# A change to a kernel

A Trainium2 kernel in raw Bass. Each change is traced through the code before it is run; then its result is given, and at the end why.

## The inputs

From the reference program:

~~~python
kernel_name = 'mk_lm_tower_d1_tok_ids512_r4_524c9d'
~~~

The reference program's inputs, by name, type and shape:

~~~text
x: int32 [128, 128]
L0_tok_emb: float32 [8000, 128]
L0_tok_pos_enc: float32 [1026, 128]
L0_tok_Wq: float32 [4, 128, 128]
L0_tok_bq: float32 [4, 128]
L0_tok_Wk: float32 [4, 128, 128]
L0_tok_bk: float32 [4, 128]
L0_tok_Wv: float32 [4, 128, 128]
L0_tok_bv: float32 [4, 128]
L0_tok_Wo: float32 [4, 128, 128]
L0_tok_bo: float32 [4, 128]
L0_tok_ln1_g: float32 [4, 128]
L0_tok_ln1_b: float32 [4, 128]
L0_tok_W1: float32 [4, 128, 512]
L0_tok_b1: float32 [4, 512]
L0_tok_W2: float32 [4, 512, 128]
L0_tok_b2: float32 [4, 128]
L0_tok_ln2_g: float32 [4, 128]
L0_tok_ln2_b: float32 [4, 128]
L0_attn_Wq: float32 [128, 64]
L0_attn_Wk: float32 [128, 64]
L0_attn_Wv: float32 [128, 128]
L0_attn_Wg: float32 [128, 128]
L0_attn_Wgk1: float32 [128, 16]
L0_attn_Wgk2: float32 [16, 64]
L0_attn_bgk2: float32 [64]
L0_attn_Wo: float32 [128, 128]
L0_ffn_switch_w: float32 [16, 128]
L0_ffn_switch_b: float32 [16]
L0_ffn_expert_w: float32 [16, 128, 128]
L0_ffn_expert_b: float32 [16, 128]
~~~

## The kernel

This version passes the check below. Parts that the changes do not touch are left out, as marked.

~~~python
from contextlib import ExitStack
import concourse.bass as bass
from concourse import mybir
F32 = mybir.dt.float32
BF16 = mybir.dt.bfloat16
I32 = mybir.dt.int32
U32 = mybir.dt.uint32
ALU = mybir.AluOpType
ACT = mybir.ActivationFunctionType
AX_X = mybir.AxisListType.X
P = 128
D = 128
LAYERS = 4
HEAD = 16
DFF = 512
FB = DFF // P
S = 128
SEQS = 4
TILE = SEQS * S
STREAMS = 2
GH = 4
GK = 16
GV = 32
HALF = S // 2
E = 16
ROW = D + 4
CHUNKS = 10
SLOTS = CHUNKS * P
FAR = 1.0e6
LAG = 4
VEC = ["bq", "bk", "bv", "bo", "ln1_g", "ln1_b", "b2", "ln2_g", "ln2_b", "b1_0", "b1_1", "b1_2", "b1_3"]
NV = len(VEC)
STAGES = ["embed"]
# ... lines 34 to 36 left out
def stage_order():
    for i in range(len(STAGES) + LAG):
        if i < len(STAGES):
            yield 0, STAGES[i]
        if i >= LAG:
            yield 1, STAGES[i - LAG]
def build(nc, tok, emb, pos, wq, wk, wv, wo, w1, w2, vec, gq, gk, gv, gg, gk1_t, gk2, gb, go, go_t, sw, sb, ew, eb, out):
    VOCAB = emb.shape[0]
    B = tok.shape[1] - STREAMS * SEQS
    N = B * S
    TILES = B // SEQS
    PAIRS = TILES // STREAMS
    CAP = int(1.2 * N / E)
    assert CAP <= SLOTS and E * SLOTS < FAR and N < FAR
    with ExitStack() as ctx:
        def sbuf(name, shape, dt=F32):
            return ctx.enter_context(nc.sbuf_tensor(name, shape, dt))
        def sem(name):
            return ctx.enter_context(nc.semaphore(name))
        slots_dram = nc.dram_tensor("slot_rows", (E * SLOTS, ROW), F32, kind="Internal").ap()
# ... lines 57 to 75 left out
        zcol = sbuf("zcol", [P, 6, LAYERS])
        zb1 = sbuf("zb1", [P, LAYERS, FB])
# ... lines 78 to 81 left out
        wqs = sbuf("wqs", [P, LAYERS, D])
        wks = sbuf("wks", [P, LAYERS, D])
        wvs = sbuf("wvs", [P, LAYERS, D])
# ... lines 85 to 108 left out
        def per_stream(name, shape, dt=F32):
            return [sbuf(f"{name}{s}", shape, dt) for s in range(STREAMS)]
# ... lines 111 to 116 left out
        eq = per_stream("eq", [P, TILE])
        ek = per_stream("ek", [P, TILE])
        qf = per_stream("qf", [P, TILE])
        kf = per_stream("kf", [P, TILE])
# ... lines 121 to 123 left out
        cx = per_stream("cx", [P, TILE])
        sq = per_stream("sq", [P, TILE])
        rs = per_stream("rs", [P, TILE])
        n1 = per_stream("n1", [P, TILE])
        hid = per_stream("hid", [P, FB, TILE])
        hT = per_stream("hT", [P, TILE])
        row = per_stream("row", [P, SEQS, ROW])
# ... lines 131 to 151 left out
        before = sbuf("before", [P, STREAMS * SEQS + 1, E])
        banks = [[ctx.enter_context(nc.psum_tensor(f"bank{s}{i}", [P, 512], F32)) for i in range(4)]
                 for s in range(STREAMS)]
        mn, lsp, G, dG, dX, eQ, eK, eX = eq, ek, t, u, rs, qf, kf, kv
        Q, K0, K1, V, gl, sg, gsil = cx, sq, n1, eq, ek, x, x
        load_w = sem("load_w")
        const = sem("const")
# ... lines 159 to 163 left out
        def each(name):
            return [sem(f"{name}{s}") for s in range(STREAMS)]
# ... lines 166 to 170 left out
        x0 = each("x0")
        s_qkv = each("s_qkv")
        s_exp = each("s_exp")
        s_min = each("s_min")
        s_elu = each("s_elu")
        s_kv = each("s_kv")
        s_sum = each("s_sum")
        s_tu = each("s_tu")
        s_rcp = each("s_rcp")
        s_cx = each("s_cx")
        s_z = each("s_z")
        s_sq = each("s_sq")
        s_var = each("s_var")
        s_rs = each("s_rs")
        s_y = each("s_y")
        s_h = each("s_h")
        s_relu = each("s_relu")
        g_hT = each("g_hT")
        g_proj = each("g_proj")
        g_act = each("g_act")
        g_dve = each("g_dve")
        g_pool = each("g_pool")
        g_score = each("g_score")
        g_mask = each("g_mask")
        g_o = each("g_o")
        g_h2 = each("g_h2")
        r_act = each("r_act")
        r_dve = each("r_dve")
        r_cnt = each("r_cnt")
        row_out = each("row_out")
        plain_out = each("plain_out")
        f_in = [sem("f_in0"), sem("f_in1")]
# ... lines 203 to 220 left out
        R_BEF = STREAMS * SEQS + 1
        ftr = banks[0]
        fyb = banks[1]
        xfT = [t[0], u[0], cx[0], sq[0]]
        zero_col = sbuf("zero_col", [P, 1])
        xin = [sbuf("xin0", [P, CHUNKS, ROW]), sbuf("xin1", [P, CHUNKS, ROW])]
        xfn = [eq[0], ek[0], qf[0], kf[0]]
        idp = [sbuf("idp0", [P, CHUNKS], U32), sbuf("idp1", [P, CHUNKS], U32)]
        yo = [sbuf("yo0", [P, CHUNKS, D]), sbuf("yo1", [P, CHUNKS, D])]
        NG_ACT = 13
        NG_DVE = 11
        NG_POOL = 2
        R_ACT = 8
        R_DVE = 19
        WLOADS = 24
        block = ctx.enter_context(nc.Block())
        PER_Y = 2 * LAYERS + 1
        def slot_rows(e):
            return slots_dram[bass.ds(e * SLOTS, SLOTS), :].rearrange("(p c) r -> p c r", p=P)
        alone = {e: sem(f"alone_{e}") for e in ("pool", "dve")}
        def wait_alone(eng, s, value):
            eng.wait_ge(s, value)
            eng.sem_inc(alone["pool" if eng.engine == nc.gpsimd.engine else "dve"], 1)
        @block.sync
        def _(sp):
            loads = [
                (vecs[:], vec), (posT[:], pos), (wqs[:], wq.rearrange("l i o -> i l o")),
                (wks[:], wk.rearrange("l i o -> i l o")), (wvs[:], wv.rearrange("l i o -> i l o")),
                (wos[:], wo.rearrange("l i o -> i l o")), (w1s[:], w1.rearrange("l i o -> i l o")),
# ... lines 250 to 269 left out
            def store_plain(it, s):
                sp.wait_ge(r_act[s], it * R_ACT + R_ACT)
                sp.dma_start(out_tile(it, s), plain[s][:]).then_inc(plain_out[s], 16)
            def out_tile(it, s):
                return out[bass.ds(it * (STREAMS * TILE) + s * TILE, TILE), :].rearrange("(q p) d -> p q d", p=P)
# ... lines 275 to 305 left out
        def _(pe):
# ... lines 307 to 310 left out
            for l in range(LAYERS):
                v = vecs[:, l * NV:(l + 1) * NV]
                if l > 0:
                    beta = vecs[:, (l - 1) * NV + VEC.index("ln2_b"):(l - 1) * NV + VEC.index("ln2_b") + 1]
                else:
                    beta = zero_col[:]
                for i, w in enumerate((wqs, wks, wvs)):
                    pe.matmul(b0[:, 3 * l + i:3 * l + i + 1], w[:, l, :], beta, start=True, stop=True)
                pe.matmul(b0[:, 16 + l:17 + l], centre[:], work[:, l, 0:1], start=True, stop=True)
                pe.matmul(b0[:, 20 + l:21 + l], centre[:], work[:, l, 1:2], start=True, stop=True)
                g = VEC.index("ln1_b")
                for j in range(FB):
                    pe.matmul(b0[:, 32 + FB * l + j:33 + FB * l + j], w1s[:, l, j * P:(j + 1) * P], v[:, g:g + 1],
                              start=True, stop=True)
            pe.matmul(b0[:, 24:25], centre[:],
                      vecs[:, (LAYERS - 1) * NV + VEC.index("ln2_b"):(LAYERS - 1) * NV + VEC.index("ln2_b") + 1],
                      start=True, stop=True)
            pe.matmul(b1_[:, 0:P], gk1s[:], gk2s[:], start=True, stop=True)
            pe.matmul(b2_[:, 0:E], centre[:], sws[:], start=True, stop=True).then_inc(prep_pe, 1)
            pe.wait_ge(prep_dve, 2)
            pe.matmul(b3[:, 0:E], goT[:], csw[:], start=True, stop=True).then_inc(prep_pe, 1)
            pe.wait_ge(ready, 1)
            def embed(it, s):
                b = banks[s][0]
                pe.wait_ge(rows_in[s], it * (16 * SEQS) + 16 * SEQS)
                for q in range(SEQS):
                    mm = pe.transpose(b[:, q * S:(q + 1) * S], rows[s][:, q, :], ident[:])
                mm.then_inc(embT[s], 1)
            def qkv(it, s, l):
                if l == 0:
                    pe.wait_ge(x0[s], it + 1)
                else:
                    pe.wait_ge(s_y[s], it * PER_Y + 2 * l)
                for i, w in enumerate((wqs, wks, wvs)):
                    pe.matmul(banks[s][i][:], w[:, l, :], x[s][:], start=True, stop=True).then_inc(s_qkv[s], 1)
            def sums(it, s, l):
                pe.wait_ge(s_elu[s], it * (2 * LAYERS) + 2 * l + 2)
                pe.matmul(banks[s][3][:], head_sum[:], kf[s][:], start=True, stop=True).then_inc(s_sum[s], 1)
                pe.wait_ge(s_kv[s], it * LAYERS + l + 1)
                pe.matmul(banks[s][1][:], head_sum[:], kv[s][:], start=True, stop=True).then_inc(s_sum[s], 1)
            def mix(it, s, l):
                pe.matmul(banks[s][0][:], res1[:, l, :], x[s][:], start=True, stop=False)
                pe.wait_ge(s_cx[s], it * LAYERS + l + 1)
                pe.matmul(banks[s][0][:], wos[:, l, :], cx[s][:], start=False, stop=True).then_inc(s_z[s], 1)
            def var(it, s, n, b):
                pe.wait_ge(s_sq[s], it * PER_Y + n + 1)
                pe.matmul(banks[s][b][:], mean_all[:], sq[s][:], start=True, stop=True).then_inc(s_var[s], 1)
            def up(it, s, l):
                pe.wait_ge(s_y[s], it * PER_Y + 2 * l + 1)
                for j, b in enumerate((3, 1, 2, 0)):
                    pe.matmul(banks[s][b][:], w1s[:, l, j * P:(j + 1) * P], n1[s][:], start=True, stop=True) \
                        .then_inc(s_h[s], 1)
            def down(it, s, l):
                for j in range(FB):
                    pe.wait_ge(s_relu[s], it * (FB * LAYERS) + FB * l + j + 1)
                    if j == 0:
                        pe.matmul(banks[s][3][:], res2[:, l, :], n1[s][:], start=True, stop=False)
                    mm = pe.matmul(banks[s][3][:], w2s[:, l, j, :], hid[s][:, j, :], start=False, stop=j == FB - 1)
                mm.then_inc(s_z[s], 1)
            def centre_(it, s):
                pe.wait_ge(s_y[s], it * PER_Y + 2 * LAYERS)
                pe.matmul(banks[s][0][:], res3[:], x[s][:], start=True, stop=True).then_inc(s_z[s], 1)
            def gates(it, s):
                pe.wait_ge(s_y[s], it * PER_Y + PER_Y)
                for b, w in enumerate((gates_w, gqs, gks, ggs)):
                    pe.matmul(banks[s][b][:], w[:], hid[s][:, 0, :], start=True, stop=True).then_inc(g_proj[s], 1)
            def values(it, s):
                pe.wait_ge(g_act[s], it * NG_ACT + 1)
                pe.wait_ge(g_dve[s], it * NG_DVE + 1)
                for q in range(SEQS):
                    mm = pe.matmul(banks[s][0][:, q * S:(q + 1) * S], hid[s][:, 0, q * S:(q + 1) * S], gvs[:],
                                   start=True, stop=True)
                mm.then_inc(g_proj[s], 1)
            def scores(it, s):
                pe.wait_ge(g_dve[s], it * NG_DVE + 10)
                pe.wait_ge(g_pool[s], it * NG_POOL + 1)
                pe.wait_ge(g_act[s], it * NG_ACT + 7)
                for h in range(GH):
                    r = slice(32 * h, 32 * h + 32)
                    for q in range(SEQS):
                        for half, K in enumerate((K0, K1)):
                            c = q * S + half * HALF
                            mm = pe.matmul(banks[s][h][:, c:c + HALF], K[s][r, q * S:(q + 1) * S],
                                           Q[s][r, c:c + HALF], start=True, stop=True)
                    mm.then_inc(g_score[s], 1)
            def outs(it, s):
                for h in range(GH):
                    pe.wait_ge(g_mask[s], it * GH + h + 1)
                    for q in range(SEQS):
                        mm = pe.matmul(banks[s][0][32 * h:32 * h + 32, q * S:(q + 1) * S],
                                       V[s][:, q * S + 32 * h:q * S + 32 * h + 32],
                                       hid[s][:, h, q * S:(q + 1) * S], start=True, stop=True)
                mm.then_inc(g_o[s], 1)
            def ovar(it, s):
                pe.wait_ge(g_act[s], it * NG_ACT + 11)
                pe.matmul(banks[s][1][:], mean_v[:], sq[s][:], start=True, stop=True).then_inc(g_o[s], 1)
            def project(it, s):
                pe.wait_ge(g_hT[s], it + 1)
                pe.wait_ge(g_pool[s], it * NG_POOL + 2)
                for q in range(SEQS):
                    c = slice(q * S, (q + 1) * S)
                    pe.matmul(banks[s][2][:, c], cx[s][:, c], gos[:], start=True, stop=False)
                    pe.matmul(banks[s][2][:, c], hT[s][:, c], ident[:], start=False, stop=True)
                for q in range(SEQS):
                    c = slice(q * S, (q + 1) * S)
                    pe.matmul(banks[s][3][:, q * E:(q + 1) * E], cx[s][:, c], gocsw[:], start=True, stop=False)
                    mm = pe.matmul(banks[s][3][:, q * E:(q + 1) * E], hT[s][:, c], csw[:], start=False, stop=True)
                mm.then_inc(g_h2[s], 1)
            def route(it, s):
                pe.wait_ge(r_dve[s], it * R_DVE + 11)
                o = ohb[s][:].rearrange("p q e -> p (q e)")
                pe.matmul(banks[s][1][:, 0:SEQS * E], tri[:], o, start=True, stop=True)
                pe.matmul(banks[s][1][:, SEQS * E:2 * SEQS * E], ones_b[:], o, start=True, stop=True) \
                    .then_inc(r_cnt[s], 1)
            with pe.Fori(0, PAIRS) as it:
                for s, name in stage_order():
# ... lines 427 to 444 left out
                    elif name == "route":
                        route(it, s)
                    elif name[0] == "qkv":
                        qkv(it, s, name[1])
                    elif name[0] == "sums":
                        sums(it, s, name[1])
                    elif name[0] == "mix":
                        mix(it, s, name[1])
                    elif name[0] == "var1":
                        var(it, s, 2 * name[1], 2)
                    elif name[0] == "up":
                        up(it, s, name[1])
                    elif name[0] == "down":
                        down(it, s, name[1])
                    elif name[0] == "var2":
                        var(it, s, 2 * name[1] + 1, 1)
            def expert_chunk(e, c, cc):
                pe.wait_ge(f_xf, e * CHUNKS + c + 1)
                pe.transpose(ftr[cc % 4][:, 0:P], xfn[cc % 4][:, 0:P], ident[:]).then_inc(f_tr, 1)
            def expert_product(e, c, cc):
                pe.wait_ge(f_xT, e * CHUNKS + c + 1)
                pe.wait_ge(f_o, e * CHUNKS + c + 1)
                o = fyb[cc % 4][:, 0:P]
                pe.matmul(o, xfT[cc % 4][:, 0:P], ews[:, bass.ds(e, 1), :].rearrange("p a d -> p (a d)"),
                          start=True, stop=False)
                pe.matmul(o, ones_r[:], ebs[0:1, bass.ds(e, 1), :].rearrange("p a d -> p (a d)"),
                          start=False, stop=True).then_inc(f_y, 1)
            with pe.Fori(0, E // 2) as e2:
                for i in range(2 * CHUNKS + 1):
                    if i < 2 * CHUNKS:
                        expert_chunk(e2 * 2 + i // CHUNKS, i % CHUNKS, i)
                    if i >= 1:
                        expert_product(e2 * 2 + (i - 1) // CHUNKS, (i - 1) % CHUNKS, i - 1)
        @block.scalar
        def _(act):
            act.preload_act_table_set("natural_log_exp_and_others")
            act.wait_ge(ready, 1)
            def qkv(it, s, l):
                act.wait_ge(s_qkv[s], it * (3 * LAYERS) + 3 * l + 1)
                act.activation(eq[s][:], banks[s][0][:], ACT.Exp, bias=zcol[:, 0, l:l + 1]).then_inc(s_exp[s], 1)
                act.wait_ge(s_qkv[s], it * (3 * LAYERS) + 3 * l + 2)
                act.activation(ek[s][:], banks[s][1][:], ACT.Exp, bias=zcol[:, 2, l:l + 1]).then_inc(s_exp[s], 1)
            def sums(it, s, l):
                act.wait_ge(s_tu[s], it * (2 * LAYERS) + 2 * l + 1)
                act.activation(t[s][:], t[s][:], ACT.Ln, bias=eps_attn[:]).then_inc(s_rcp[s], 1)
                act.wait_ge(s_rcp[s], it * (2 * LAYERS) + 2 * l + 1)
                act.activation(t[s][:], t[s][:], ACT.Exp, scale=-1.0).then_inc(s_rcp[s], 1)
            def square(it, s, n, b, shift):
                act.wait_ge(s_z[s], it * PER_Y + n + 1)
                act.activation(sq[s][:], banks[s][b][:], ACT.Square, bias=shift).then_inc(s_sq[s], 1)
            def deviation(it, s, n, b, eps):
                act.wait_ge(s_var[s], it * PER_Y + n + 1)
                act.activation(rs[s][:], banks[s][b][:], ACT.Ln, bias=eps[:]).then_inc(s_rs[s], 1)
                act.wait_ge(s_rs[s], it * (2 * PER_Y) + 2 * n + 1)
                act.activation(rs[s][:], rs[s][:], ACT.Exp, scale=-0.5).then_inc(s_rs[s], 1)
            def gates(it, s):
                act.wait_ge(g_proj[s], it * 5 + 1)
                act.activation(lsp[s][:], banks[s][0][:], ACT.Abs, bias=gbs[:]).then_inc(g_act[s], 1)
                act.wait_ge(g_act[s], it * NG_ACT + 1)
                act.activation(lsp[s][:], lsp[s][:], ACT.Exp, scale=-1.0).then_inc(g_act[s], 1)
                act.wait_ge(g_act[s], it * NG_ACT + 2)
                act.activation(lsp[s][:], lsp[s][:], ACT.Ln, bias=one_c[:]).then_inc(g_act[s], 1)
                act.wait_ge(g_dve[s], it * NG_DVE + 2)
                act.activation(hid[s][:, 1, :], hid[s][:, 2, :], ACT.Exp, scale=-1.0).then_inc(g_act[s], 1)
                act.wait_ge(g_act[s], it * NG_ACT + 4)
                act.activation(hid[s][:, 1, :], hid[s][:, 1, :], ACT.Ln, bias=one_c[:]).then_inc(g_act[s], 1)
                act.wait_ge(g_act[s], it * NG_ACT + 5)
                act.activation(hid[s][:, 1, :], hid[s][:, 1, :], ACT.Exp, scale=-1.0).then_inc(g_act[s], 1)
            def values(it, s):
                act.wait_ge(g_proj[s], it * 5 + 5)
                act.wait_ge(g_dve[s], it * NG_DVE + 3)
                act.activation(V[s][:], banks[s][0][:], ACT.Copy).then_inc(g_act[s], 1)
            def decay(it, s):
                act.wait_ge(g_dve[s], it * NG_DVE + 5)
                act.activation(eQ[s][:], dG[s][:], ACT.Exp, scale=1.0 / 16).then_inc(g_act[s], 1)
                act.activation(eK[s][:], dG[s][:], ACT.Exp, scale=-1.0 / 16).then_inc(g_act[s], 1)
                act.wait_ge(g_dve[s], it * NG_DVE + 6)
                act.activation(eX[s][:, 0:SEQS * HALF], dX[s][:, 0:SEQS * HALF], ACT.Exp, scale=1.0 / 16) \
                    .then_inc(g_act[s], 1)
            def outs(it, s):
                act.wait_ge(g_o[s], it * 2 + 1)
                act.activation(sq[s][:], banks[s][0][:], ACT.Square).then_inc(g_act[s], 1)
            def ovar(it, s):
                act.wait_ge(g_o[s], it * 2 + 2)
                act.activation(rs[s][:], banks[s][1][:], ACT.Ln, bias=eps_norm[:]).then_inc(g_act[s], 1)
                act.wait_ge(g_act[s], it * NG_ACT + 12)
                act.activation(rs[s][:], rs[s][:], ACT.Exp, scale=-0.5).then_inc(g_act[s], 1)
            def project(it, s):
                act.wait_ge(g_h2[s], it + 1)
                act.wait_ge(row_free[s], it + 1)
                act.activation(row[s][:, :, 0:D], banks[s][2][:].rearrange("p (q d) -> p q d", q=SEQS), ACT.Copy) \
                    .then_inc(r_act[s], 1)
            def stats(it, s):
                act.wait_ge(r_dve[s], it * R_DVE + 2)
                act.activation(lnv[s][:], mv[s][:, :, 1], ACT.Ln, bias=eps_norm[:]).then_inc(r_act[s], 1)
                act.wait_ge(r_act[s], it * R_ACT + 2)
                act.activation(row[s][:, :, D + 1], lnv[s][:], ACT.Exp, scale=-0.5).then_inc(r_act[s], 1)
            def route(it, s):
                act.wait_ge(r_dve[s], it * R_DVE + 6)
                act.activation(ex[s][:], lgm[s][:], ACT.Exp).then_inc(r_act[s], 1)
            def slots(it, s):
                act.wait_ge(r_dve[s], it * R_DVE + 17)
                act.wait_ge(plain_free[s], it + 1)
                for q in range(SEQS):
                    act.activation(plain[s][:, q, :], row[s][:, q, 0:D], ACT.Identity, bias=sc3[s][:, q:q + 1],
                                   scale=sc2[s][:, q:q + 1]).then_inc(r_act[s], 1)
            with act.Fori(0, PAIRS) as it:
                for s, name in stage_order():
# ... lines 553 to 567 left out
                        project(it, s)
                    elif name == "stats":
                        stats(it, s)
                    elif name == "route":
                        route(it, s)
                    elif name == "slots":
                        slots(it, s)
                    elif name[0] == "qkv":
                        qkv(it, s, name[1])
                    elif name[0] == "sums":
                        sums(it, s, name[1])
                    elif name[0] == "mix":
                        square(it, s, 2 * name[1], 0, zmix[:, name[1]:name[1] + 1])
                    elif name[0] == "var1":
                        deviation(it, s, 2 * name[1], 2, eps_tower)
                    elif name[0] == "down":
                        square(it, s, 2 * name[1] + 1, 3, zdown[:, name[1]:name[1] + 1])
                    elif name[0] == "var2":
                        deviation(it, s, 2 * name[1] + 1, 1, eps_tower)
            with act.Fori(0, E // 2) as e2:
                for i in range(2 * CHUNKS):
                    act.wait_ge(f_tr, e2 * (2 * CHUNKS) + i + 1)
                    act.activation(xfT[i % 4][:, 0:P], ftr[i % 4][:, 0:P], ACT.Copy).then_inc(f_xT, 1)
        @block.vector
        def _(dve):
            dve.memset(zero_col[:], 0.0).then_inc(const, 1)
            dve.wait_ge(load_w, 16 * WLOADS)
            dve.wait_ge(const, 5)
            def col(l, name):
                i = l * NV + VEC.index(name)
                return vecs[:, i:i + 1]
            for l in range(LAYERS):
                beta = col(l - 1, "ln2_b") if l else zero_col[:]
                dve.tensor_tensor(work[:, l, 0:1], col(l, "bo"), beta, ALU.add)
                last = dve.tensor_tensor(work[:, l, 1:2], col(l, "b2"), col(l, "ln1_b"), ALU.add)
# ... lines 603 to 605 left out
            for l in range(LAYERS):
                wm.append((wos[:, l, :], k))
                k += 1
                for j in range(FB):
                    wm.append((w2s[:, l, j, :], k))
                    k += 1
# ... lines 612 to 617 left out
            dve.wait_ge(prep_v, 1)
            dve.tensor_scalar(wmean[:, 0:k - GH], wmean[:, 0:k - GH], 1.0 / D, None, ALU.mult)
            dve.tensor_scalar(wmean[:, k - GH:k], wmean[:, k - GH:k], 1.0 / GV, None, ALU.mult).then_inc(prep_v, 1)
            dve.wait_ge(prep_v, 2)
            for w, i in wm:
                last = dve.tensor_scalar(w, w, wmean[:, i:i + 1], None, ALU.subtract)
            dve.wait_ge(prep_pe, 1)
            b0, b1_, b2_, b3 = banks[0]
            dve.tensor_copy(gates_w[:], b1_[:, 0:P])
            dve.tensor_copy(csw[:], b2_[:, 0:E]).then_inc(prep_dve, 1)
            for l in range(LAYERS):
                for i, name in enumerate(("bq", "bk")):
                    dve.tensor_tensor(zcol[:, 2 * i, l:l + 1], b0[:, 3 * l + i:3 * l + i + 1], col(l, name), ALU.add)
                dve.tensor_tensor(zcol[:, 4, l:l + 1], b0[:, 3 * l + 2:3 * l + 3], col(l, "bv"), ALU.add)
                for j in range(FB):
                    dve.tensor_tensor(zb1[:, l, j:j + 1], b0[:, 32 + FB * l + j:33 + FB * l + j], col(l, f"b1_{j}"),
                                      ALU.add)
            dve.tensor_copy(zmix[:], b0[:, 16:16 + LAYERS])
# ... lines 636 to 638 left out
            for i in range(2):
                dve.tensor_scalar(zcol[:, 2 * i + 1, :], zcol[:, 2 * i, :], 1.0, None, ALU.add)
            for l in range(LAYERS):
                if l:
                    g = col(l - 1, "ln2_g")
                    for w in (wqs, wks, wvs):
                        dve.tensor_scalar(w[:, l, :], w[:, l, :], g, None, ALU.mult)
                    dve.tensor_scalar(res1[:, l, :], centre[:], g, None, ALU.mult)
                else:
                    dve.tensor_copy(res1[:, l, :], centre[:])
                g = col(l, "ln1_g")
                dve.tensor_scalar(w1s[:, l, :], w1s[:, l, :], g, None, ALU.mult)
                dve.tensor_scalar(res2[:, l, :], centre[:], g, None, ALU.mult)
            dve.tensor_scalar(res3[:], centre[:], col(LAYERS - 1, "ln2_g"), None, ALU.mult)
            dve.memset(before[:, 0, :], 0.0)
            dve.wait_ge(prep_pe, 2)
            dve.tensor_copy(gocsw[:], b3[:, 0:E]).then_inc(prep_v, 1)
            dve.wait_ge(prep_v, 4)
            def token_rows(it, s):
                n = it * 3
                dve.wait_ge(ids_in[s], it * 16 + 16)
                dve.tensor_scalar(idf[s][:], ids[s][:], 0.0, float(VOCAB), ALU.is_lt, ALU.mult).then_inc(idx_step[s], 1)
                dve.tensor_copy(idn[s][:], ids[s][:]).then_inc(idx_step[s], 1)
                dve.wait_ge(idx_step[s], n + 2)
                dve.tensor_tensor(idf[s][:], idf[s][:], idn[s][:], ALU.add).then_inc(idx_step[s], 1)
                dve.wait_ge(idx_step[s], n + 3)
                dve.tensor_scalar(idx[s][:], idf[s][:], 0.0, float(VOCAB - 1), ALU.max, ALU.min) \
                    .then_inc(idx_done[s], 1)
            for s in range(STREAMS):
                token_rows(0, s)
            dve.memset(void_col[:], 0.0).then_inc(ready, 1)
            def embed(it, s):
                dve.wait_ge(embT[s], it + 1)
                dve.scalar_tensor_tensor(out=x[s][:].rearrange("p (q t) -> p q t", q=SEQS),
                                         in0=banks[s][0][:].rearrange("p (q t) -> p q t", q=SEQS), scalar=D ** 0.5,
                                         in1=posT[:].unsqueeze(1).to_broadcast([P, SEQS, S]),
                                         op0=ALU.mult, op1=ALU.add).then_inc(x0[s], 1)
            def qkv(it, s, l):
                for i, (e, f, b) in enumerate(((eq, qf, 0), (ek, kf, 1))):
                    dve.wait_ge(s_min[s], it * (2 * LAYERS) + 2 * l + i + 1)
                    dve.scalar_tensor_tensor(out=f[s][:], in0=banks[s][b][:], scalar=zcol[:, 3 * i, l:l + 1],
                                             in1=e[s][:], op0=ALU.add, op1=ALU.max).then_inc(s_elu[s], 1)
                dve.wait_ge(s_qkv[s], it * (3 * LAYERS) + 3 * l + 3)
                dve.wait_ge(s_elu[s], it * (2 * LAYERS) + 2 * l + 2)
                dve.scalar_tensor_tensor(out=kv[s][:], in0=banks[s][2][:], scalar=zcol[:, 4, l:l + 1], in1=kf[s][:],
                                         op0=ALU.add, op1=ALU.mult).then_inc(s_kv[s], 1)
            def sums(it, s, l):
                dve.wait_ge(s_sum[s], it * (2 * LAYERS) + 2 * l + 1)
                dve.scalar_tensor_tensor(out=t[s][:], in0=qf[s][:], scalar=1.0, in1=banks[s][3][:],
                                         op0=ALU.add, op1=ALU.mult).then_inc(s_tu[s], 1)
                dve.wait_ge(s_sum[s], it * (2 * LAYERS) + 2 * l + 2)
                dve.scalar_tensor_tensor(out=u[s][:], in0=qf[s][:], scalar=1.0, in1=banks[s][1][:],
                                         op0=ALU.add, op1=ALU.mult).then_inc(s_tu[s], 1)
            def normed(it, s, n, b, shift, dst):
                dve.wait_ge(s_rs[s], it * (2 * PER_Y) + 2 * n + 2)
                dve.scalar_tensor_tensor(out=dst, in0=banks[s][b][:], scalar=shift, in1=rs[s][:],
                                         op0=ALU.add, op1=ALU.mult).then_inc(s_y[s], 1)
            def up(it, s, l):
                for j, b in enumerate((3, 1, 2, 0)):
                    dve.wait_ge(s_h[s], it * (FB * LAYERS) + FB * l + j + 1)
                    dve.tensor_scalar(hid[s][:, j, :], banks[s][b][:], zb1[:, l, j:j + 1], 0.0, ALU.add, ALU.max) \
                        .then_inc(s_relu[s], 1)
            def gates(it, s):
                dve.wait_ge(g_proj[s], it * 5 + 1)
                dve.wait_ge(g_act[s], it * NG_ACT + 1)
                dve.tensor_scalar(mn[s][:], banks[s][0][:], gbs[:], 0.0, ALU.add, ALU.min).then_inc(g_dve[s], 1)
                dve.wait_ge(g_proj[s], it * 5 + 4)
                dve.tensor_scalar(hid[s][:, 2, :], banks[s][3][:], -40.0, None, ALU.max).then_inc(g_dve[s], 1)
                dve.wait_ge(g_act[s], it * NG_ACT + 3)
                dve.wait_ge(g_dve[s], it * NG_DVE + 1)
                dve.tensor_tensor(lsp[s][:], mn[s][:], lsp[s][:], ALU.subtract).then_inc(g_dve[s], 1)
                dve.wait_ge(g_dve[s], it * NG_DVE + 3)
                dve.tensor_tensor_scan(G[s][:], restart[:].rearrange("p q t -> p (q t)"), lsp[s][:], 0.0,
                                       ALU.mult, ALU.add).then_inc(g_dve[s], 1)
            def decay(it, s):
                dve.wait_ge(g_dve[s], it * NG_DVE + 4)
                g4 = G[s][:].rearrange("p (q f t) -> p q f t", q=SEQS, f=2)
# ... lines 716 to 736 left out
                dve.wait_ge(g_hT[s], it + 1)
                dve.tensor_tensor(gsil[s][:], banks[s][3][:], hid[s][:, 1, :], ALU.mult).then_inc(g_dve[s], 1)
            def scores(it, s):
                dve.wait_ge(g_score[s], it * GH + 1)
                for h in range(GH):
                    dve.wait_ge(g_score[s], it * GH + h + 1)
                    dve.tensor_tensor(hid[s][:, h, :].rearrange("p (q t) -> p q t", q=SEQS),
                                      banks[s][h][:].rearrange("p (q t) -> p q t", q=SEQS),
                                      causal[:].unsqueeze(1).to_broadcast([P, SEQS, S]), ALU.mult) \
                        .then_inc(g_mask[s], 1)
            def ovar(it, s):
                dve.wait_ge(g_act[s], it * NG_ACT + 13)
                dve.tensor_tensor(u[s][:], banks[s][0][:], rs[s][:], ALU.mult).then_inc(g_dve[s], 1)
            def project(it, s):
                n = it * R_DVE
                dve.wait_ge(r_act[s], it * R_ACT + 1)
                for q in range(SEQS):
                    last = dve.bn_stats(st[s][:, q, :], row[s][:, q, 0:D])
                last.then_inc(r_dve[s], 1)
                wait_alone(dve, r_dve[s], n + 1)
                for q in range(SEQS):
                    last = dve.bn_aggr(mv[s][:, q, :], st[s][:, q, :])
                last.then_inc(r_dve[s], 1)
            def bc(a, n=E):
                return a.unsqueeze(2).to_broadcast([P, SEQS, n])
            def stats(it, s):
# ... lines 763 to 769 left out
                dve.wait_ge(r_dve[s], n + 4)
                dve.tensor_reduce(mx[s][:], lg[s][:], AX_X, ALU.max).then_inc(r_dve[s], 1)
                dve.wait_ge(r_dve[s], n + 5)
                dve.tensor_tensor(lgm[s][:], lg[s][:], bc(mx[s][:]), ALU.subtract).then_inc(r_dve[s], 1)
# ... lines 774 to 776 left out
                dve.wait_ge(r_dve[s], n + 8)
                dve.tensor_reduce(m2[s][:], cand[s][:], AX_X, ALU.max).then_inc(r_dve[s], 1)
                dve.wait_ge(r_dve[s], n + 9)
                dve.tensor_tensor(oh[s][:], rank[:], bc(m2[s][:]), ALU.is_equal).then_inc(r_dve[s], 1)
                dve.tensor_tensor(ohb[s][:], rank[:], bc(m2[s][:]), ALU.is_equal).then_inc(r_dve[s], 1)
            def route(it, s):
# ... lines 783 to 790 left out
                dve.wait_ge(r_dve[s], n + 14)
                dve.tensor_scalar(sc2[s][:], sc1[s][:], 1.0, None, ALU.add).then_inc(r_dve[s], 1)
                dve.scalar_tensor_tensor(out=sc3[s][:], in0=sc1[s][:], scalar=-1.0, in1=mv[s][:, :, 0],
                                         op0=ALU.mult, op1=ALU.mult).then_inc(r_dve[s], 1)
# ... lines 795 to 859 left out
            def row_number(e, b):
                dve.tensor_copy(idp[b][:], xin[b][:, :, D + 3]).then_inc(f_id, 1)
            def norm_chunk(e2, i):
                b, c = i // CHUNKS, i % CHUNKS
                if c == 0:
                    dve.wait_ge(f_in[b], e2 * 16 + 16)
                    dve.wait_ge(f_free[b], e2 + 1)
                    row_number(e2, b)
                if i >= 4:
                    dve.wait_ge(f_tr, e2 * (2 * CHUNKS) + i - 3)
                dve.tensor_scalar(xfn[i % 4][:, 0:D], xin[b][:, c, 0:D], xin[b][:, c, D:D + 1],
                                  xin[b][:, c, D + 1:D + 2], ALU.subtract, ALU.mult).then_inc(f_xf, 1)
            def finish_chunk(e2, i):
                b, c = i // CHUNKS, i % CHUNKS
                dve.wait_ge(f_y, e2 * (2 * CHUNKS) + i + 1)
                dve.scalar_tensor_tensor(out=yo[b][:, c, :], in0=fyb[i % 4][:, 0:D], scalar=xin[b][:, c, D + 2:D + 3],
                                         in1=xin[b][:, c, 0:D], op0=ALU.mult, op1=ALU.add).then_inc(f_o, 1)
# ... lines 877 to 883 left out
        def _(pool):
# ... lines 885 to 912 left out
            pool.wait_ge(pool_step, 9)
            pool.tensor_scalar(mean_v[:], mean_v[:], 1.0 / GV, None, ALU.mult).then_inc(const, 1)
            pool.tensor_copy(rank[:], rank_i[:])
            pool.tensor_copy(token_no[:], token_i[:]).then_inc(const, 1)
            pool.tensor_tensor(centre[:], ident[:], mean_all[:], ALU.subtract).then_inc(const, 1)
            def gather(it, s):
                wait_alone(pool, idx_done[s], it + 1)
                for q in range(SEQS):
                    pool.indirect_dma_start(rows[s][:, q, :], None, emb, bass.IndirectOffsetOnAxis(
                        ap=idx[s][:, q:q + 1], axis=0), bounds_check=VOCAB - 1, oob_is_err=False) \
                        .then_inc(rows_in[s], 16)
            for s in range(STREAMS):
                gather(0, s)
                pool.sem_inc(row_free[s], 1)
                pool.sem_inc(plain_free[s], 1)
            for b in range(2):
                pool.sem_inc(f_free[b], 1)
            pool.sem_inc(f_o, 4)
            pool.wait_ge(void_out, 16 * E)
            pool.wait_ge(ready, 1)
            def qkv(it, s, l):
                for i, e in enumerate((eq, ek)):
                    wait_alone(pool, s_exp[s], it * (2 * LAYERS) + 2 * l + i + 1)
                    if i == 0:
                        pool.tensor_scalar(e[s][:], e[s][:], 1.0, -1.0, ALU.min, ALU.add).then_inc(s_min[s], 1)
                    else:
                        pool.tensor_scalar(e[s][:], e[s][:], 1.0, None, ALU.min).then_inc(s_min[s], 1)
            def sums(it, s, l):
                pool.wait_ge(s_rcp[s], it * (2 * LAYERS) + 2 * l + 2)
                pool.wait_ge(s_tu[s], it * (2 * LAYERS) + 2 * l + 2)
                pool.tensor_tensor(cx[s][:], u[s][:], t[s][:], ALU.mult).then_inc(s_cx[s], 1)
            def centre_(it, s):
                i = (LAYERS - 1) * NV
                g, b = i + VEC.index("ln2_g"), i + VEC.index("ln2_b")
                wait_alone(pool, s_y[s], it * PER_Y + 2 * LAYERS)
                pool.tensor_scalar(hT[s][:], x[s][:], vecs[:, g:g + 1], vecs[:, b:b + 1], ALU.mult, ALU.add) \
                    .then_inc(g_hT[s], 1)
            def decay(it, s):
                wait_alone(pool, g_dve[s], it * NG_DVE + 8)
                k = [a[s][:].rearrange("p (q f t) -> p q f t", q=SEQS, f=2)[:, :, 1, :] for a in (K1, K0)]
                pool.tensor_copy(k[0], k[1]).then_inc(g_pool[s], 1)
            def ovar(it, s):
                pool.wait_ge(g_dve[s], it * NG_DVE + 11)
                pool.tensor_tensor(cx[s][:], u[s][:], gsil[s][:], ALU.mult).then_inc(g_pool[s], 1)
            def scatter(it, s):
                pool.wait_ge(r_slot[s], it * 7 + 7)
                wait_alone(pool, r_dve[s], it * R_DVE + 19)
                for q in range(SEQS):
                    pool.indirect_dma_start(slots_dram, bass.IndirectOffsetOnAxis(ap=slot[s][:, q:q + 1], axis=0),
                                            row[s][:, q, :], None, bounds_check=E * SLOTS - 1, oob_is_err=False) \
                        .then_inc(row_out[s], 16)
            with pool.Fori(0, PAIRS) as it:
                for s, name in stage_order():
                    if name == ("up", 0):
                        pool.wait_ge(embT[s], it + 1)
                        gather(it + 1, s)
                    elif name == "centre":
                        centre_(it, s)
                    elif name == "decay":
                        decay(it, s)
                    elif name == "ovar":
                        ovar(it, s)
                    elif name == "slots":
                        scatter(it, s)
                    elif name[0] == "qkv":
                        qkv(it, s, name[1])
                    elif name[0] == "sums":
                        sums(it, s, name[1])
            for s in range(STREAMS):
                pool.wait_ge(rows_in[s], 16 * SEQS * (PAIRS + 1))
                pool.wait_ge(plain_out[s], 16 * PAIRS)
            with pool.Fori(0, E // 2) as e2:
                for b in range(2):
                    for c in range(CHUNKS):
                        wait_alone(pool, f_o, e2 * (2 * CHUNKS) + b * CHUNKS + c + 5)
                        pool.indirect_dma_start(out, bass.IndirectOffsetOnAxis(ap=idp[b][:, c:c + 1], axis=0),
                                                yo[b][:, c, :], None, bounds_check=N - 1, oob_is_err=False) \
                            .then_inc(f_out[b], 16)
_VECS = {"bq": "L0_tok_bq", "bk": "L0_tok_bk", "bv": "L0_tok_bv", "bo": "L0_tok_bo", "ln1_g": "L0_tok_ln1_g",
         "ln1_b": "L0_tok_ln1_b", "b2": "L0_tok_b2", "ln2_g": "L0_tok_ln2_g", "ln2_b": "L0_tok_ln2_b"}
def kernel(**inputs):
    import numpy as np
    import concourse.bacc as bacc
# ... lines 996 to 999 left out
    for l in range(LAYERS):
        for name in VEC:
            if name in _VECS:
                columns.append(a[_VECS[name]][l])
            else:
                j = int(name[-1])
                columns.append(a["L0_tok_b1"][l, j * P:(j + 1) * P])
# ... lines 1007 to 1021 left out
    for name, v in ins:
        v = np.ascontiguousarray(v)
        arrays[f"in_{name}"] = v
        args.append(nc.dram_tensor(f"in_{name}", v.shape, mybir.dt.from_np(v.dtype), kind="ExternalInput").ap())
    b = a["x"].shape[0]
    args.append(nc.dram_tensor("out_rows", (b * S, D), F32, kind="ExternalOutput").ap())
# ... lines 1028 to 1031 left out
~~~

## The check

Each version is built for the chip and then run in the instruction-level simulator with its race detector on. The run must end, and the outputs must be finite and agree with the reference within bounds. A version can fail by a data race, a semaphore race, a deadlock, NaN or inf, wrong values, a read of memory that it has not written, or a refusal by the build. The simulator fills memory that was never written with NaN and refuses most reads of bytes that still belong to an earlier tile.

## Change 1, to the kernel above

~~~diff
--- before.py
+++ after.py
@@ -184,7 +184,7 @@
         s_rs = each("s_rs")
         s_y = each("s_y")
         s_h = each("s_h")
-        s_relu = each("s_relu")
+        s_relu = [each("s_relu_act"), each("s_relu_dve")]
         g_hT = each("g_hT")
         g_proj = each("g_proj")
         g_act = each("g_act")
@@ -341,10 +341,10 @@
                     pe.wait_ge(x0[s], it + 1)
                 else:
                     pe.wait_ge(s_y[s], it * PER_Y + 2 * l)
-                for i, w in enumerate((wqs, wks, wvs)):
-                    pe.matmul(banks[s][i][:], w[:, l, :], x[s][:], start=True, stop=True).then_inc(s_qkv[s], 1)
+                for b, w in ((1, wks), (0, wqs), (2, wvs)):
+                    pe.matmul(banks[s][b][:], w[:, l, :], x[s][:], start=True, stop=True).then_inc(s_qkv[s], 1)
             def sums(it, s, l):
-                pe.wait_ge(s_elu[s], it * (2 * LAYERS) + 2 * l + 2)
+                pe.wait_ge(s_elu[s], it * (2 * LAYERS) + 2 * l + 1)
                 pe.matmul(banks[s][3][:], head_sum[:], kf[s][:], start=True, stop=True).then_inc(s_sum[s], 1)
                 pe.wait_ge(s_kv[s], it * LAYERS + l + 1)
                 pe.matmul(banks[s][1][:], head_sum[:], kv[s][:], start=True, stop=True).then_inc(s_sum[s], 1)
@@ -362,7 +362,7 @@
                         .then_inc(s_h[s], 1)
             def down(it, s, l):
                 for j in range(FB):
-                    pe.wait_ge(s_relu[s], it * (FB * LAYERS) + FB * l + j + 1)
+                    pe.wait_ge(s_relu[j % 2][s], it * (FB // 2 * LAYERS) + FB // 2 * l + j // 2 + 1)
                     if j == 0:
                         pe.matmul(banks[s][3][:], res2[:, l, :], n1[s][:], start=True, stop=False)
                     mm = pe.matmul(banks[s][3][:], w2s[:, l, j, :], hid[s][:, j, :], start=False, stop=j == FB - 1)
@@ -481,14 +481,19 @@
             act.wait_ge(ready, 1)
             def qkv(it, s, l):
                 act.wait_ge(s_qkv[s], it * (3 * LAYERS) + 3 * l + 1)
+                act.activation(ek[s][:], banks[s][1][:], ACT.Exp, bias=zcol[:, 2, l:l + 1]).then_inc(s_exp[s], 1)
+                act.wait_ge(s_qkv[s], it * (3 * LAYERS) + 3 * l + 2)
                 act.activation(eq[s][:], banks[s][0][:], ACT.Exp, bias=zcol[:, 0, l:l + 1]).then_inc(s_exp[s], 1)
-                act.wait_ge(s_qkv[s], it * (3 * LAYERS) + 3 * l + 2)
-                act.activation(ek[s][:], banks[s][1][:], ACT.Exp, bias=zcol[:, 2, l:l + 1]).then_inc(s_exp[s], 1)
             def sums(it, s, l):
                 act.wait_ge(s_tu[s], it * (2 * LAYERS) + 2 * l + 1)
                 act.activation(t[s][:], t[s][:], ACT.Ln, bias=eps_attn[:]).then_inc(s_rcp[s], 1)
                 act.wait_ge(s_rcp[s], it * (2 * LAYERS) + 2 * l + 1)
                 act.activation(t[s][:], t[s][:], ACT.Exp, scale=-1.0).then_inc(s_rcp[s], 1)
+            def up(it, s, l):
+                for j, b in ((0, 3), (2, 2)):
+                    act.wait_ge(s_h[s], it * (FB * LAYERS) + FB * l + j + 1)
+                    act.activation(hid[s][:, j, :], banks[s][b][:], ACT.Relu, bias=zb1[:, l, j:j + 1]) \
+                        .then_inc(s_relu[0][s], 1)
             def square(it, s, n, b, shift):
                 act.wait_ge(s_z[s], it * PER_Y + n + 1)
                 act.activation(sq[s][:], banks[s][b][:], ACT.Square, bias=shift).then_inc(s_sq[s], 1)
@@ -580,6 +585,8 @@
                         square(it, s, 2 * name[1], 0, zmix[:, name[1]:name[1] + 1])
                     elif name[0] == "var1":
                         deviation(it, s, 2 * name[1], 2, eps_tower)
+                    elif name[0] == "up":
+                        up(it, s, name[1])
                     elif name[0] == "down":
                         square(it, s, 2 * name[1] + 1, 3, zdown[:, name[1]:name[1] + 1])
                     elif name[0] == "var2":
@@ -674,30 +681,41 @@
                                          in1=posT[:].unsqueeze(1).to_broadcast([P, SEQS, S]),
                                          op0=ALU.mult, op1=ALU.add).then_inc(x0[s], 1)
             def qkv(it, s, l):
-                for i, (e, f, b) in enumerate(((eq, qf, 0), (ek, kf, 1))):
-                    dve.wait_ge(s_min[s], it * (2 * LAYERS) + 2 * l + i + 1)
-                    dve.scalar_tensor_tensor(out=f[s][:], in0=banks[s][b][:], scalar=zcol[:, 3 * i, l:l + 1],
-                                             in1=e[s][:], op0=ALU.add, op1=ALU.max).then_inc(s_elu[s], 1)
+                n = it * (2 * LAYERS) + 2 * l
+                dve.wait_ge(s_exp[s], n + 1)
+                dve.tensor_scalar(ek[s][:], ek[s][:], 1.0, None, ALU.min).then_inc(s_min[s], 1)
+                dve.wait_ge(s_min[s], n + 1)
+                dve.scalar_tensor_tensor(out=kf[s][:], in0=banks[s][1][:], scalar=zcol[:, 3, l:l + 1], in1=ek[s][:],
+                                         op0=ALU.add, op1=ALU.max).then_inc(s_elu[s], 1)
+                dve.wait_ge(s_exp[s], n + 2)
+                dve.tensor_scalar(eq[s][:], eq[s][:], 1.0, -1.0, ALU.min, ALU.add).then_inc(s_min[s], 1)
                 dve.wait_ge(s_qkv[s], it * (3 * LAYERS) + 3 * l + 3)
-                dve.wait_ge(s_elu[s], it * (2 * LAYERS) + 2 * l + 2)
+                dve.wait_ge(s_elu[s], n + 1)
                 dve.scalar_tensor_tensor(out=kv[s][:], in0=banks[s][2][:], scalar=zcol[:, 4, l:l + 1], in1=kf[s][:],
                                          op0=ALU.add, op1=ALU.mult).then_inc(s_kv[s], 1)
+                dve.wait_ge(s_min[s], n + 2)
+                dve.scalar_tensor_tensor(out=qf[s][:], in0=banks[s][0][:], scalar=zcol[:, 0, l:l + 1], in1=eq[s][:],
+                                         op0=ALU.add, op1=ALU.max).then_inc(s_elu[s], 1)
             def sums(it, s, l):
+                dve.wait_ge(s_elu[s], it * (2 * LAYERS) + 2 * l + 2)
                 dve.wait_ge(s_sum[s], it * (2 * LAYERS) + 2 * l + 1)
                 dve.scalar_tensor_tensor(out=t[s][:], in0=qf[s][:], scalar=1.0, in1=banks[s][3][:],
                                          op0=ALU.add, op1=ALU.mult).then_inc(s_tu[s], 1)
                 dve.wait_ge(s_sum[s], it * (2 * LAYERS) + 2 * l + 2)
                 dve.scalar_tensor_tensor(out=u[s][:], in0=qf[s][:], scalar=1.0, in1=banks[s][1][:],
                                          op0=ALU.add, op1=ALU.mult).then_inc(s_tu[s], 1)
+                dve.wait_ge(s_tu[s], it * (2 * LAYERS) + 2 * l + 2)
+                dve.wait_ge(s_rcp[s], it * (2 * LAYERS) + 2 * l + 2)
+                dve.tensor_tensor(cx[s][:], u[s][:], t[s][:], ALU.mult).then_inc(s_cx[s], 1)
             def normed(it, s, n, b, shift, dst):
                 dve.wait_ge(s_rs[s], it * (2 * PER_Y) + 2 * n + 2)
                 dve.scalar_tensor_tensor(out=dst, in0=banks[s][b][:], scalar=shift, in1=rs[s][:],
                                          op0=ALU.add, op1=ALU.mult).then_inc(s_y[s], 1)
             def up(it, s, l):
-                for j, b in enumerate((3, 1, 2, 0)):
+                for j, b in ((1, 1), (3, 0)):
                     dve.wait_ge(s_h[s], it * (FB * LAYERS) + FB * l + j + 1)
                     dve.tensor_scalar(hid[s][:, j, :], banks[s][b][:], zb1[:, l, j:j + 1], 0.0, ALU.add, ALU.max) \
-                        .then_inc(s_relu[s], 1)
+                        .then_inc(s_relu[1][s], 1)
             def gates(it, s):
                 dve.wait_ge(g_proj[s], it * 5 + 1)
                 dve.wait_ge(g_act[s], it * NG_ACT + 1)
@@ -930,17 +948,6 @@
             pool.sem_inc(f_o, 4)
             pool.wait_ge(void_out, 16 * E)
             pool.wait_ge(ready, 1)
-            def qkv(it, s, l):
-                for i, e in enumerate((eq, ek)):
-                    wait_alone(pool, s_exp[s], it * (2 * LAYERS) + 2 * l + i + 1)
-                    if i == 0:
-                        pool.tensor_scalar(e[s][:], e[s][:], 1.0, -1.0, ALU.min, ALU.add).then_inc(s_min[s], 1)
-                    else:
-                        pool.tensor_scalar(e[s][:], e[s][:], 1.0, None, ALU.min).then_inc(s_min[s], 1)
-            def sums(it, s, l):
-                pool.wait_ge(s_rcp[s], it * (2 * LAYERS) + 2 * l + 2)
-                pool.wait_ge(s_tu[s], it * (2 * LAYERS) + 2 * l + 2)
-                pool.tensor_tensor(cx[s][:], u[s][:], t[s][:], ALU.mult).then_inc(s_cx[s], 1)
             def centre_(it, s):
                 i = (LAYERS - 1) * NV
                 g, b = i + VEC.index("ln2_g"), i + VEC.index("ln2_b")
@@ -974,10 +981,6 @@
                         ovar(it, s)
                     elif name == "slots":
                         scatter(it, s)
-                    elif name[0] == "qkv":
-                        qkv(it, s, name[1])
-                    elif name[0] == "sums":
-                        sums(it, s, name[1])
             for s in range(STREAMS):
                 pool.wait_ge(rows_in[s], 16 * SEQS * (PAIRS + 1))
                 pool.wait_ge(plain_out[s], 16 * PAIRS)
~~~

### Trace

1. Hunks in diff order.
 - `s_relu` becomes two lists, `s_relu_act*` and `s_relu_dve*`.
 - PE `qkv`: issue order becomes K (bank 1), Q (bank 0), V (bank 2). PE `sums` waits `s_elu` at 2l+1 instead of 2l+2.
 - PE `down`: the wait goes to `s_relu[j % 2][s]`.
 - ACT `qkv`: ek first, then eq. A new ACT `up` does Relu for hid blocks 0 and 2 from banks 3 and 2, with its dispatch line.
 - DVE `qkv`: takes both minima (eq, ek), reorders kf, kv, qf. DVE `sums` gains an `s_elu` wait and the `cx` product. DVE `up` keeps blocks 1 and 3.
 - Pool: `qkv` and `sums` and their dispatch go.

2. Relu semaphores. `each("s_relu_act")` yields one semaphore per stream. ACT raises only `s_relu[0][s]`, twice per layer; DVE raises only `s_relu[1][s]`, twice. PE waits `it * (FB // 2 * LAYERS) + FB // 2 * l + j // 2 + 1`. For it=0, l=0 that gives j=0: act 1, j=1: dve 1, j=2: act 2, j=3: dve 2. For l=3, j=3: 6+1+1=8, the eighth DVE increment; at it=1, l=0, j=0 it is 8+1=9. Each counter has one producer engine. This closes.

3. ACT `up` operands. Block 0 is in bank 3 and block 2 in bank 2, matching PE's `enumerate((3, 1, 2, 0))`, so `s_h` values 4l+1 and 4l+3 are right. Bias `zb1[:, l, j:j + 1]` is a per-partition column; PSUM to SBUF is legal for ScalarE, and Relu is filler in every activation table set, by the Trainium skill's ScalarE page. Does PE `down` overwrite bank 3 while ACT reads it? Its j=0 matmul follows the wait on `s_relu[0][s]`, which follows that ACT read. Bank 1, bank 2 and bank 0 are not written by `down`. Values closed.

4. qkv order across PE and ACT. `s_qkv` 1 is K in bank 1 and ACT reads bank 1 with `zcol[:, 2, ...]`; 2 is Q in bank 0 with `zcol[:, 0, ...]`; 3 is V, awaited by DVE as 3l+3. Matching. On DVE, kf uses `zcol[:, 3]` (k bias plus 1) against min(ek,1), and qf uses `zcol[:, 0]` against min(eq,1)-1. The old code used column 3*i with i=0 and 1, so the algebra is the same.

5. DVE `qkv` counts, l=0, it=0, n=0: s_exp≥1; min ek gives s_min=1; wait 1; kf gives s_elu=1; s_exp≥2; min eq gives s_min=2; s_qkv≥3, s_elu≥1; kv gives s_kv=1; s_min≥2; qf gives s_elu=2. Each same-engine read-after-write has a semaphore wait. At l=3, n=6: s_exp 7 and 8, s_elu 7 and 8. No count is off.

6. DVE `sums`: waits s_elu 2 for qf, s_sum 1, writes t; s_sum 2, writes u; then s_tu 2, s_rcp 2, then `cx`. ACT needs only s_tu 1 to produce both s_rcp increments, so there is no cycle. PE's second sum needs s_kv, raised earlier by DVE. `cx` raises `s_cx` once per layer, which PE `mix` awaits as l+1. Removed Pool waits: the `wait_alone` calls also raised `alone["pool"]`, for which no wait is printed; nothing printed is starved.

7. PE `sums` with the weaker wait. Question: what did `s_elu` at 2l+2 protect besides kf? Formerly the second `s_elu` increment was kf, following qf on DVE, so the wait meant both DVE reads of banks 0 and 1 were done. Now value 2l+1 means kf only. The bank 3 matmul reads kf: safe. The bank 1 matmul writes where kf's operation and ACT's ek read: both precede s_elu 2l+1. Safe.

8. Bank 0. The new qf is `in0=banks[s][0][:]`, the last instruction of DVE `qkv`, after kv. The next PE writer of that bank is in `mix`: `pe.matmul(banks[s][0][:], res1[:, l, :], x[s][:], start=True, stop=False)`, issued before `pe.wait_ge(s_cx[s], ...)`. The newest DVE fact PE holds for the stream is `s_kv` at l+1, raised by the instruction before qf. So neither `s_kv` nor `s_elu` 2l+1 covers qf's read. The ACT read of bank 0 is covered, since DVE waited s_exp n+2 before kv.

9. Could another stream's wait between `sums` and `mix` close it? `stage_order` yields stream 1 only for i >= LAG = 4. `STAGES = ["embed"]` starts the list; the additions are in the left-out lines, but the natural reading of the printed stage names is qkv, sums, mix, var1, up, down, var2 per layer. Then embed is i=0, qkv 0 is 1, sums 0 is 2, mix 0 is 3, all before stream 1 begins. On PE, `sums(it, 0, 0)` is then directly followed by `mix(it, 0, 0)`, with no wait in front of the first bank 0 matmul.

10. Other trips under that order. Stream 0, l≥1: its sums falls beside stream 1's `up`, whose PE wait on `s_y[1]` is raised by a DVE instruction after stream 0's qf; DVE's strict FIFO may order it there. Stream 1: after its sums, PE runs stream 0's `var2`, which waits `s_sq[0]` from ACT; that chain goes back to stream 0's relus, which DVE issues before stream 1's qkv. It gives nothing about stream 1's qf. So stream 1 is exposed in its layers and stream 0 in layer 0.

11. Timing cannot order it: after kv, DVE starts qf while PE starts the kv matmul and then the res1 matmul. The Trainium skill's PSUM page states that a TensorE write beside a VectorE read of the same bank and quadrant is a collision that the hardware does not arbitrate, so it needs a semaphore. If the write lands first, qf would also take res1 products instead of Q.

12. Remaining: `down`'s hid reads, `cx` on DVE versus PE's earlier reads (ordered through s_z, s_sq, s_var, s_rs, s_y in the layer chain) bring no further finding. No new allocation apart from two semaphores.

13. Weighing: counts, operands and arithmetic hold. The fault is the unordered pair in step 8: DVE's qf read of bank 0 against PE's `res1` write of bank 0, first met in layer 0 of stream 0. No printed wait joins them, and no deadlock precedes it. The forecast is a data race on a PSUM bank; wrong values would only be its consequence.

Verdict before the run: it fails with a data race (chance of passing: 4 in 100).

### Result

The version failed with a data race.

~~~text
PsumBankConflict: PSUM bank conflict (core 0): PE WRITE(bank00) and the earlier DVE READ(bank00) both use PSUM bank 0, partitions 0-31, and nothing orders them: the earlier instruction is DVE instruction #137 and engine PE is only synchronized with DVE instructions through #136.
Prior Instruction I-1670 : DVE TensorScalarPtr wait:S[s_min0]>=R[DVE_tmp_1658] out=[dt.float32@qf0_set:[[512, 128], [1, 512]]] in=[dt.float32@bank00_set:[[512, 128], [1, 512]], dt.float32@zcol_set:[[24, 128], [1, 1]], dt.float32@eq0_set:[[512, 128], [1, 512]]] op0=AluOpType.add reverse0=False op1=AluOpType.max reverse1=False apply_transpose=False is_tensor_scalar_addr=False is_scalar_tensor_tensor=True is_tensor_tensor_scan=False negate_second_output=False  update:S[s_elu0]++1
Current Instruction I-286 :  PE Matmult out=[dt.float32@bank00_set:[[512, 128], [1, 512]]] in=[dt.float32@x0_set:[[512, 128], [1, 512]], dt.float32@res1_set:[[512, 128], [1, 128]]] start_tensor_calc=True stop_tensor_calc=False tile_size=(128, 128) tile_position=(0, 0) 
~~~

## Trying a fix

Step 8 found it. DVE instruction #137, I-1670, is `qf` reading bank00 and raising `s_elu0`; PE's I-286 is the `res1` write in `mix`. PE knows DVE only through #136, the `s_kv` increment. PE needs the second `s_elu` before that write, while its early sums may stay.

~~~diff
--- before.py
+++ after.py
@@ -350,4 +350,5 @@
                 pe.matmul(banks[s][1][:], head_sum[:], kv[s][:], start=True, stop=True).then_inc(s_sum[s], 1)
             def mix(it, s, l):
+                pe.wait_ge(s_elu[s], it * (2 * LAYERS) + 2 * l + 2)
                 pe.matmul(banks[s][0][:], res1[:, l, :], x[s][:], start=True, stop=False)
                 pe.wait_ge(s_cx[s], it * LAYERS + l + 1)
~~~

The added wait orders every `res1` write after the layer's `qf` read, for both streams. It also covers ACT's `eq` read, since `qf` follows `s_min` 2 and `s_exp` 2. The count is two per layer, eight per trip. No cycle arises: `qf` waits on nothing from `mix`. The remaining risk is a hidden ordering that the removed Pool waits gave to left-out lines; the printed chains show none. Chance of passing: 88 in 100.

The patched version passed the check.

The run confirms that the added wait removes the reported conflict and that no second fault shows in the simulator; the patched version was not run on a chip. It cures the fault without surplus order: only the `res1` product's chance to start beside `qf` is given up. The early `sums`, the K-first order and the split relu stay. Stream 1 and the later layers share the patched line, and no run tested them alone.

## Why change 1 failed

The deciding rule is on the Trainium skill's PSUM page: a TensorE write and a VectorE read of one bank and quadrant must be ordered, because the hardware neither stalls nor arbitrates. In the passing kernel `qf` came before `kf` on DVE, so PE's wait for 2l+2 covered both reads. On a chip the two accesses could collide, which raises an error and can give `qf` wrong data, or `qf` could read `res1` products.

The trace in hindsight. The forecast of failure was right. Step 8 decided it: neither `s_kv` nor `s_elu` at 2l+1 covers the read by `qf`.

Step 10's remark that "DVE's strict FIFO may order it there" is hedged. The message counts DVE instructions in order, which fits the remark, but no run shown tests stream 0's later layers alone.

Step 9 guesses the stage order, since the additions to `STAGES` are left out; the message, with stream 0's bank, supports its finding for stream 0. Step 10's later layers and stream 1 rest on the same guess. The wait in the patched version stands in `mix`, so it covers every layer and both streams whatever that order is. The pass bears out the relu and count checks of steps 2 to 6 for the simulator.

To carry over. When instructions are reordered on one engine and a consumer's wait is lowered to match, list every buffer and PSUM bank whose release the old wait also covered, and check that the next writer of each is still ordered after its new last reader, for example by a wait on that reader's increment or, where the reader is a compute instruction, on the increment of a later compute instruction of its engine.
